# A change to a kernel

A Trainium2 kernel in raw Bass. Each change is traced through the code before it is run; then its result is given, and at the end why.

## The inputs

From the reference program:

~~~python
kernel_name = 'mk_gnn_ffn_d1_gnn_r8_90c850'
~~~

The reference program's inputs, by name, type and shape:

~~~text
x: float32 [1250, 768]
src: int32 [40000]
dst: int32 [40000]
L0_gnn_W1: float32 [768, 768]
L0_gnn_att_src1: float32 [768]
L0_gnn_att_dst1: float32 [768]
L0_gnn_b1: float32 [768]
L0_gnn_W2: float32 [768, 768]
L0_gnn_att_src2: float32 [768]
L0_gnn_att_dst2: float32 [768]
L0_gnn_b2: float32 [768]
L0_ffn_Wqk: float32 [768, 1536]
L0_ffn_bqk: float32 [1536]
L0_ffn_Wv: float32 [3, 768, 256]
L0_ffn_bv: float32 [3, 256]
L0_ffn_conv_w: float32 [256, 1, 3]
L0_ffn_conv_b: float32 [256]
L0_ffn_glob: float32 [4, 256]
L0_ffn_pos_bias: float32 [64, 64]
L0_ffn_Wg1: float32 [768, 32]
L0_ffn_bg1: float32 [32]
L0_ffn_Wg2: float32 [32, 3]
L0_ffn_bg2: float32 [3]
L0_ffn_Wp: float32 [768, 768]
L0_ffn_bp: float32 [768]
~~~

## The kernel

This version passes the check below. Parts that the changes do not touch are left out, as marked.

~~~python
import numpy as np
import concourse.bass as bass
from concourse import mybir
from contextlib import ExitStack
F32 = mybir.dt.float32
F32R = mybir.dt.float32r
BF16 = mybir.dt.bfloat16
FP16 = mybir.dt.float16
I32 = mybir.dt.int32
U16 = mybir.dt.uint16
BYTES = {F32: 4, F32R: 4, I32: 4, BF16: 2, FP16: 2, U16: 2}
ALU = mybir.AluOpType
ACT = mybir.ActivationFunctionType
AX = mybir.AxisListType
N = 1250
E = 40000
D = 768
HEADS = 3
HD = D // HEADS
GATE = 32
T = 125
NT = N // T
P = 128
KC = D // P
HALF = D // 2
HC = HD // P
G = 80
GE = E // G
ET = GE // T
W = 20
WP = (N + W - 1) // W
CTW = N + W
ACT_COLUMNS = 9
SHARES = 6
# ... lines 35 to 40 stand in the diff
NEG_SLOPE = 0.2
FAR = -1e30
ROUND = 12582912.0
WB = HD
WG = WB + GATE
BLOCKS = 3 * HEADS
SPAN = ((0, 418), (418, 416), (834, 416))
BANK = 512
SCALE = HD ** -0.5
TURNED_PARTS = (slice(0, 4), slice(4, NT))
Y_LOADS = (range(0, 1), range(1, 3), range(3, 8), range(8, 9), range(9, 10))
PARTS = ((1, 0), (0, 1), (0, 0))
HIGH_FIRST = ((0, 0), (0, 1), (1, 0))
class Own:
    def __init__(self, eng, sem):
        self.eng, self.sem, self.base, self.n = eng, sem, 0, 0
    def mark(self, ins):
        ins.then_inc(self.sem, 1)
        self.n += 1
    def wait(self):
        self.eng.wait_ge(self.sem, self.base + self.n)
    def done(self, ins):
        self.mark(ins)
        self.wait()
    def enter(self, i, steps):
        kept = (self.base, self.n, steps)
        self.base, self.n = self.base + self.n + i * steps, 0
        return kept
    def leave(self, kept, times):
        base, n, steps = kept
        assert self.n == steps, (self.n, steps)
        self.base, self.n = base, n + times * steps
def program(nc, x, src, dst, gnn, ffn, out):
    ctx = ExitStack()
    with ctx:
# ... lines 76 to 94 left out
        small = sb("small", [P, 8], F32, after("stat"))
        flag = sb("flag", [1, 1], I32, after("small"))
# ... lines 97 to 115 left out
        oh_src = sb("oh_src", [T, RING, ET, OHS], BF16, after("minus_half"))
        oh_win = sb("oh_win", [T, RING, ET, NT * W], BF16, after("oh_src"))
        countsT = sb("countsT", [T, NT, CTW], U16, after("oh_win"))
        iota = sb("iota", [T, NT * W], FP16, after("countsT"))
        bases = sb("bases", [1, G], I32, after("iota"))
# ... lines 121 to 124 left out
        tab_low = sb("tab_low", [T, G, ET, 2], FP16, after("Wraw"))
        tab_win = sb("tab_win", [T, G, ET, 2], FP16, after("tab_low"))
        tab_dst = sb("tab_dst", [T, ET, G], F32, after("tab_win"))
        tab_high = sb("tab_high", [T, ET, G], F32, after("tab_dst"))
        e0 = tensors["H_hi"][0]
        dst_i = sb("dst_i", [G, GE], I32, e0)
        src_i = sb("src_i", [G, GE], I32, e0 + 4096)
        dst_f = sb("dst_f", [G, GE], F32, e0 + 2 * 4096)
        src_high = sb("src_high", [G, GE], F32, e0 + 3 * 4096)
        src_low = sb("src_low", [G, GE], F32, e0 + 4 * 4096)
        rel = sb("rel", [G, GE], F32, e0 + 5 * 4096)
        win = sb("win", [G, GE], F32, e0 + 6 * 4096)
        iota_i = sb("iota_i", [T, NT * W], I32, e0 + 7 * 4096)
        attb = sb("attb", [P, 2, D], F32, e0 + 8 * 4096)
        junk_w = sb("junk_w", [P, D], F32, e0 + 10 * 4096)
        tab_rel = sb("tab_rel", [T, ET, G], F32, tensors["h_raw"][0])
        tab_ok = sb("tab_ok", [T, ET, G], F32, after("tab_rel"))
        tab_to = sb("tab_to", [T, ET, G], F32, tensors["xt_raw"][0])
# ... lines 143 to 208 left out
        PS = ctx.enter_context(nc.psum_tensor("PS", [P, 8, 512], F32))
        def blocks(bank, n):
            return PS[:, bank:bank + (n + 3) // 4, :].rearrange("p b (q c) -> p (b q) c", c=P)[:, 0:n, :]
        def bank(b, rows, cols):
            return PS[0:rows, b, 0:cols]
# ... lines 214 to 228 left out
        onehots_ready, group_counted, window_free = (sem(s) for s in
            ("onehots_ready", "group_counted", "window_free"))
        countsT_filled, countsT_ready = sem("countsT_filled"), sem("countsT_ready")
# ... lines 232 to 239 left out
        LAYER = [{name: sem(f"{name}_{l}") for name in (
            "bias_in", "slope_ready", "asb_turned", "asb_ready", "line_ready", "arg_ready", "exp_ready",
            "probs_ready", "probs_turned", "pt_hi", "pt_lo", "rows_done", "rows_out", "rows_turned",
            "xt_hi", "xt_lo", "msgs_done", "msgs_out")} for l in range(2)]
# ... lines 244 to 270 left out
        def act_first_line(l):
            nc.scalar.wait_ge(LAYER[l]["asb_ready"], 1)
            nc.scalar.wait_ge(LAYER[l]["slope_ready"], 1)
            act_slope_line(l, 0)
        def act_slope_line(l, d):
            L = LAYER[l]
            nc.scalar.activation(prob[:, :], asb[:, :, :].rearrange("p a b -> p (a b)"), ACT.Identity,
                                 bias=ad_slope[:, bass.ds(d, 1)], scale=NEG_SLOPE).then_inc(L["line_ready"], 1)
        def act_exp_edges(l, d):
            L = LAYER[l]
            nc.scalar.wait_ge(L["arg_ready"], d + 1)
            nc.scalar.activation(prob[:, :], prob[:, :], ACT.Exp).then_inc(L["exp_ready"], 1)
        def act_line(l, d):
            nc.scalar.wait_ge(LAYER[l]["probs_turned"], 2 * d)
            act_slope_line(l, d)
            act_exp_edges(l, d)
        def act_probs_high(l, d):
            L = LAYER[l]
            for h, part in enumerate(TURNED_PARTS):
                nc.scalar.wait_ge(L["probs_turned"], 2 * d + 1 + h)
                nc.scalar.activation(PT[0][:, part, :], blocks(0, NT)[0:T, part, 0:T], ACT.Copy).then_inc(L["pt_hi"], 1)
        def act_rows_high(l, d):
            L = LAYER[l]
            if l == 0:
                nc.scalar.wait_ge(L["rows_turned"], d + 1)
                nc.scalar.activation(XT[0][:, :, :], blocks(0, KC)[:, :, 0:T], ACT.Relu).then_inc(L["xt_hi"], 1)
            else:
                nc.scalar.wait_ge(L["rows_turned"], d + 1)
                nc.scalar.activation(xnT[0][:, :, bass.ds(d * T, T)], blocks(row_bank(l, d), KC)[:, :, 0:T], ACT.Copy).then_inc(L["xt_hi"], 1)
        def act_normalise(d):
            nc.scalar.wait_ge(ln_ready, d + 1)
            nc.scalar.activation(xn2[:, :], rows[:, :], ACT.Identity, bias=ln2[:, 3:4], scale=ln2[:, 2:3]).then_inc(xn2_ready, 1)
        def act_messages_next(l, d):
            L = LAYER[l]
            if l == 0:
                nc.scalar.wait_ge(L["msgs_done"], d + 1)
                to = h_next[:, bass.ds(d, 1), :].rearrange("p a d -> p (a d)")
                nc.scalar.activation(to[:, 0:HALF], bank(5, T, HALF), ACT.Copy)
                nc.scalar.activation(to[:, HALF:D], bank(6, T, HALF), ACT.Copy)
                nc.scalar.activation(asd[:, bass.ds(d, 1), :].rearrange("p a b -> p (a b)"), PS[0:T, 6, HALF:HALF + 2], ACT.Copy).then_inc(L["msgs_out"], 1)
        def act_split(s):
            nc.scalar.wait_ge(LAYER[0]["msgs_out"], s + 2)
            nc.scalar.activation(H[0][:, s, :], h_next[:, s, :], ACT.Copy).then_inc(split_hi, 1)
        def act_attention(l):
            L = LAYER[l]
            act = nc.scalar
            if l == 1:
                act_terms(l)
# ... lines 319 to 329 stand in the diff
                act_rows_high(l, 0)
                with act.Fori(1, NT - 2) as d:
                    act_probs_high(l, d + 1)
                    act_line(l, d + 2)
                    act_messages_next(l, d - 1)
                    act_rows_high(l, d)
                act_probs_high(l, NT - 1)
                for d in (NT - 2, NT - 1):
                    act_messages_next(l, d - 1)
                    act_rows_high(l, d)
                act.wait_ge(L["rows_done"], 2 * NT)
                for s in range(NT - 1):
                    act_split(s)
                act_messages_next(l, NT - 1)
                act_split(NT - 1)
            else:
                act_normalise(0)
                act_weight(0)
                with act.Fori(1, NT - 2) as d:
                    act_probs_high(l, d + 1)
                    act_line(l, d + 2)
                    act_rows_high(l, d - 1)
                    act_normalise(d)
                act_probs_high(l, NT - 1)
                for d in (NT - 2, NT - 1):
                    act_rows_high(l, d - 1)
                    act_normalise(d)
        def counts_of(d):
            return counts[:, bass.ds(d, 1), :].rearrange("p a b -> p (a b)")
        def dve_args(l, d, own):
            L, dve, cnt = LAYER[l], nc.vector, counts_of(d)
            ad = asd[:, bass.ds(d, 1), 1:2].rearrange("p a b -> p (a b)")
            src = asb[:, :, :].rearrange("p a b -> p (a b)")
            own.done(dve.tensor_scalar(far[:, :], cnt, 0.0, FAR, ALU.is_equal, ALU.mult))
# ... lines 364 to 366 left out
            own.done(dve.tensor_tensor_reduce(out=junk[:, :], in0=src, in1=far[:, :], scale=1.0, scalar=-3e38, op0=ALU.add, op1=ALU.max, accum_out=stat[:, 0:1]))
            own.done(dve.tensor_scalar(stat[:, 1:2], stat[:, 0:1], ad, None, ALU.add))
            own.mark(dve.scalar_tensor_tensor(stat[:, 2:3], stat[:, 1:2], NEG_SLOPE, stat[:, 1:2], ALU.mult, ALU.max))
            dve.wait_ge(L["line_ready"], d + 1)
            own.done(dve.scalar_tensor_tensor(prob[:, :], src, ad, prob[:, :], ALU.add, ALU.max))
# ... lines 372 to 388 left out
        def dve_rows_out(l, d):
# ... lines 390 to 396 left out
            for h in range(2):
                part = slice(h * HALF, (h + 1) * HALF)
                dve.wait_ge(L["rows_done"], 2 * d + 1 + h)
                dve.scalar_tensor_tensor(rows[:, part], bank(3 + h, T, HALF), rden[:, bass.ds(d, 1)], other[:, part], ALU.mult, ALU.add).then_inc(L["rows_out"], 1)
        def dve_row_stats(d, own):
# ... lines 402 to 409 left out
            dve.tensor_scalar(ln2[:, 1:2], mv2[:, 1:2], LN_EPS, None, ALU.add).then_inc(var_ready, 1)
        STAT_STEPS = 3
        def dve_rows_low(l, d):
            L, dve = LAYER[l], nc.vector
            dve.wait_ge(L["xt_hi"], d + 1)
            src = blocks(row_bank(l, d), KC)[:, :, 0:T]
            if l == 0:
                dve.scalar_tensor_tensor(XT[1][:, :, :], src, 0.0, XT[0][:, :, :].bitcast(F32), ALU.max, ALU.subtract).then_inc(L["xt_lo"], 1)
            else:
                at = bass.ds(d * T, T)
                dve.tensor_tensor(xnT[1][:, :, at], src, xnT[0][:, :, at].bitcast(F32), ALU.subtract).then_inc(L["xt_lo"], 1)
        def dve_slope(l):
            nc.vector.tensor_scalar(ad_slope[:, :], asd[:, :, 1], NEG_SLOPE, None, ALU.mult).then_inc(LAYER[l]["slope_ready"], 1)
        def dve_attention(l, own):
# ... lines 424 to 431 left out
            if l == 0:
# ... lines 433 to 436 left out
                with dve.Fori(1, NT - 2) as d:
# ... lines 438 to 448 left out
            else:
# ... lines 450 to 452 left out
                with dve.Fori(1, NT - 2) as d:
# ... lines 454 to 472 left out
        def pe_attention(l):
# ... lines 474 to 477 left out
            def turn_probs(d):
                pe.wait_ge(L["probs_ready"], d + 1)
                if isinstance(d, int) and d == 0:
                    pe.wait_ge(L["asb_ready"], 1)
                if l == 0 and (not isinstance(d, int) or d >= 2):
                    pe.wait_ge(L["xt_lo"], d - 1)
                for s in range(NT):
                    last = pe.transpose(blocks(0, NT)[0:T, s, 0:T], prob[:, s * T:(s + 1) * T], ident[0:T, 0:T])
                    if s + 1 in (TURNED_PARTS[0].stop, NT):
                        last.then_inc(L["probs_turned"], 1)
            def mix(d):
                pe.wait_ge(L["pt_hi"], 2 * d + 1)
                for h in range(2):
                    if not isinstance(d, int) or d >= 1:
                        pe.wait_ge(L["rows_out"], 2 * d - 1 + h)
                    for n in range(3 * NT):
                        if h == 0 and n == TURNED_PARTS[1].start:
                            pe.wait_ge(L["pt_hi"], 2 * d + 2)
                        if h == 0 and n == 2 * NT:
                            pe.wait_ge(L["pt_lo"], d + 1)
                        (a, b), s = HIGH_FIRST[n // NT], n % NT
                        last = pe.matmul(bank(3 + h, T, HALF), PT[a][:, s, :], H[b][:, s, h * HALF:(h + 1) * HALF], start=(n == 0), stop=(n == 3 * NT - 1))
                    last.then_inc(L["rows_done"], 1)
            def turn_out(d, n):
                src = rows if l == 0 else xn2
                if l == 0:
                    pe.wait_ge(L["rows_out"], 2 * d + 2)
                    pe.wait_ge(L["pt_lo"], n)
                else:
                    pe.wait_ge(xn2_ready, d + 1)
                    if not isinstance(d, int) or d >= 1:
                        pe.wait_ge(L["xt_lo"], d)
                for k in range(KC):
                    last = pe.transpose(blocks(row_bank(l, d), KC)[:, k, 0:T], src[:, k * P:(k + 1) * P], ident[0:T, 0:T])
                last.then_inc(L["rows_turned"], 1)
            def next_messages(d):
# ... lines 514 to 524 stand in the diff
            if l == 1:
                pe.wait_ge(split_dve, NT // 2)
                pe.wait_ge(split_pool, NT // 2)
            mix(0)
            turn_probs(1)
            if l == 0:
                turn_out(0, 2)
                with pe.Fori(1, NT - 1) as d:
                    mix(d)
                    turn_probs(d + 1)
                    next_messages(d - 1)
                    turn_out(d, d + 2)
                mix(NT - 1)
                next_messages(NT - 2)
                turn_out(NT - 1, NT)
                next_messages(NT - 1)
            else:
                mix(1)
                turn_probs(2)
                turn_out(0, 0)
                with pe.Fori(2, NT - 1) as d:
                    mix(d)
                    turn_probs(d + 1)
                    turn_out(d - 1, 0)
                mix(NT - 1)
                turn_out(NT - 2, 0)
                pe_columns("q", 0, range(0, HC))
                turn_out(NT - 1, 0)
        order = []
        for e in range(HEADS):
            if e == 0:
                order += [("q", e, n) for n in range(HC * 3)]
            order += [("k", e, n) for n in range(HC * 3)] + [("v", e, 0)]
            for i in range(NT):
# ... lines 559 to 578 left out
        def pe_columns(kind, e, groups=range(HC * 3)):
            slot = "qk".index(kind)
            nc.tensor.wait_ge(ws_lo, 3 * e + slot + 1)
            for n in groups:
                b = pe_group((kind, e, n))
                c, start, size = column_group(n)
                for m in range(3 * KC):
                    (x_, y_), k = PARTS[m // KC], m % KC
                    last = nc.tensor.matmul(bank(b, P, size), Ws[x_][slot][:, k, c * P:(c + 1) * P], xnT[y_][:, k, start:start + size],
                                            start=(m == 0), stop=(m == 3 * KC - 1))
                last.then_inc(group_done, 1)
        def pe_values(e, i):
# ... lines 591 to 593 left out
            for m in range(3 * KC):
                (x_, y_), k = PARTS[m // KC], m % KC
                last = nc.tensor.matmul(bank(b, T, width), xnT[x_][:, k, i * T:(i + 1) * T], Ws[y_][2][:, k, 0:width], start=(m == 0), stop=(m == 3 * KC - 1))
            last.then_inc(group_done, 1)
        def pe_scores(e, i):
# ... lines 599 to 603 left out
            for j in range(0, width, BANK):
                size = min(BANK, width - j)
                for m in range(3 * HC):
                    (x_, y_), c = PARTS[m // HC], m % HC
                    last = nc.tensor.matmul(bank(j // BANK, T, size), qT[x_][:, c, i * T:(i + 1) * T], kT[y_][:, c, j:j + size], start=(m == 0), stop=(m == 3 * HC - 1))
# ... lines 609 to 617 left out
        def pe_weighted(e, i):
# ... lines 619 to 621 left out
            for m in range(3 * (i + 1)):
                (x_, y_), s = PARTS[m // (i + 1)], m % (i + 1)
                last = nc.tensor.matmul(bank(b, T, HD), pT[x_][:, s, :], vs[y_][:, s, :], start=(m == 0), stop=(m == 3 * (i + 1) - 1))
# ... lines 625 to 632 left out
        def pe_ffn(pe):
            pe_columns("q", 0, range(HC, 2 * HC))
            pe.wait_ge(LAYER[1]["xt_lo"], NT)
# ... lines 636 to 657 left out
        def act_column_group(kind, e, n):
# ... lines 659 to 662 left out
            nc.scalar.activation(to[:, c, start:start + size], bank(6 + u % 2, P, size), ACT.Identity, bias=bias_col(kind, e, c)).then_inc(group_hi, 1)
# ... lines 664 to 672 left out
        def act_values(e, i):
            u = USE["v", e, i]
            nc.scalar.wait_ge(group_done, u + 1)
            nc.scalar.activation(vs[0][:, i, :], bank(6 + u % 2, T, HD), ACT.Copy).then_inc(group_hi, 1)
# ... lines 677 to 724 left out
        def dve_column_group(kind, e, n):
# ... lines 726 to 729 left out
            nc.vector.scalar_tensor_tensor(to[1][:, c, start:start + size], bank(6 + u % 2, P, size), bias_col(kind, e, c),
                                           to[0][:, c, start:start + size].bitcast(F32), ALU.add, ALU.subtract).then_inc(group_free, 1)
# ... lines 732 to 734 left out
        def dve_first_queries(own):
# ... lines 736 to 738 left out
            def queries(groups):
                for n in groups:
# ... lines 741 to 743 left out
                    dve.tensor_scalar(q_raw[:, c, 1 + start:1 + start + size], bank(6 + u % 2, P, size), bias_col("q", 0, c), None, ALU.add).then_inc(group_free, 1)
# ... lines 745 to 749 left out
        def conv_tap(c, tap, own):
            dve, x_ = nc.vector, q_raw[:, c, tap:tap + N]
            if tap == 1:
                own.done(dve.tensor_scalar(pexp[:, :], x_, conv_wc[:, c, 1:2], conv_bc[:, c:c + 1], ALU.mult, ALU.add))
            elif tap == 0:
                own.done(dve.scalar_tensor_tensor(pexp[:, :], x_, conv_wc[:, c, 0:1], pexp[:, :], ALU.mult, ALU.add))
            else:
                dve.scalar_tensor_tensor(pexp[:, :], x_, conv_wc[:, c, 2:3], pexp[:, :], ALU.mult, ALU.add).then_inc(conv_ready, 1)
# ... lines 758 to 785 left out
        def dve_values(e, i):
            u = USE["v", e, i]
            nc.vector.wait_ge(group_hi, HIGH["v", e, i] + 1)
            if e == 0:
                nc.vector.tensor_tensor(gate_h[:, i, :], PS[0:T, 6 + u % 2, HD:WG], bg1_b[:, :], ALU.add)
            nc.vector.tensor_tensor(vs[1][:, i, :], bank(6 + u % 2, T, HD), vs[0][:, i, :].bitcast(F32), ALU.subtract).then_inc(group_free, 1)
        def dve_max(e, i, own):
# ... lines 793 to 795 left out
            own.done(dve.tensor_tensor(s[:, i * T:seen(i)], s[:, i * T:seen(i)], tri[:, :], ALU.add))
# ... lines 797 to 801 left out
        def dve_weighted(e, i, own):
# ... lines 803 to 807 left out
            dve.scalar_tensor_tensor(ys_out[:, m % 2, :], bank(6 + u % 2, T, HD), att_den[:, 2 + r:3 + r],
                                     bv_b[:, e * HD:(e + 1) * HD], ALU.mult, ALU.add).then_inc(group_free, 1)
# ... lines 810 to 814 left out
        def gate_over_sum(to, own):
            dve = nc.vector
            own.done(dve.tensor_tensor(gate_c[:, 0, :], gate_e[:, 0, :], gate_e[:, 1, :], ALU.add))
            own.done(dve.tensor_tensor(gate_c[:, 0, :], gate_c[:, 0, :], gate_e[:, 2, :], ALU.add))
            own.done(dve.reciprocal(gate_c[:, 0, :], gate_c[:, 0, :]))
            return dve.tensor_tensor(to[:, :, :], gate_e[:, :, :], gate_c[:, 0:1, :].to_broadcast([T, HEADS, NT]), ALU.mult)
        def gate_logits(own):
# ... lines 822 to 824 left out
            for e in range(HEADS):
                own.done(dve.tensor_tensor(gate_t[:, :, :], gate_h[:, :, :], wg2_b[:, :, e:e + 1].rearrange("p a b -> p b a").to_broadcast([T, NT, GATE]), ALU.mult))
                own.done(dve.tensor_reduce(gate_e[:, e, :], gate_t[:, :, :], AX.X, ALU.add))
                own.done(dve.tensor_scalar(gate_e[:, e, :], gate_e[:, e, :], bg2_b[:, e:e + 1], None, ALU.add))
            gate_less_max(own)
        def gate_kept(own):
# ... lines 831 to 835 left out
            for e, pair in enumerate(tests):
# ... lines 837 to 840 left out
                own.done(dve.tensor_scalar(gate_scale[:, e, :], gate_c[:, 3, :], -1.0, 1.0, ALU.mult, ALU.add))
# ... lines 842 to 888 left out
        def sp_ffn(sp):
            L = LAYER[1]
            sp.wait_ge(L["probs_ready"], NT)
            with nc.allow_non_contiguous_dma(reason="small tables, a column for each chunk"):
# ... lines 893 to 900 left out
        def _(sp):
            sp.dma_start(dst_i[:, :], dst.rearrange("(g e) -> g e", g=G)).then_inc(edges_in, 16)
            sp.dma_start(src_i[:, :], src.rearrange("(g e) -> g e", g=G)).then_inc(edges_in, 16)
            with nc.allow_non_contiguous_dma(reason="the first destination of each group"):
                sp.dma_start(bases[:, :], dst.rearrange("(o g e) -> o g e", g=G, o=1)[:, :, 0]).then_inc(bases_in, 16)
            xr = x.rearrange("(t p) d -> p t d", p=T)
            rows_in(sp, xall[:, 0:2, :], xr[:, 0:2, :], x_head_in)
            for c in range(KC):
                sp.dma_start(Wraw[:, c, 0:D], gnn[0]["W"][c * P:(c + 1) * P, :]).then_inc(w_in, 16)
            rows_in(sp, xall[:, 2:NT, :], xr[:, 2:NT, :], x_in)
            sp.wait_ge(xn_ready, NT)
            for c in range(KC):
                sp.dma_start(Wraw2[:, c, 0:D], gnn[1]["W"][c * P:(c + 1) * P, :]).then_inc(w2_in, 16)
# ... lines 914 to 990 left out
        def _(pool):
# ... lines 992 to 996 left out
            own.done(pool.iota(iota_i[:, :], pattern=[[1, NT * W]], base=0, channel_multiplier=0))
# ... lines 998 to 1016 left out
            def next_scale(i):
                at = bass.ds(i, 1)
                pool.wait_ge(squares_ready, i - 1)
                own.done(pool.tensor_tensor(varep[:, at], sums[:, at], eps[:, :], ALU.add))
                own.done(pool.tensor_tensor(rstd[:, at], varep[:, at], minus_half[:, 0:1], ALU.pow))
                pool.tensor_tensor(shift[:, at], negmean[:, at], rstd[:, at], ALU.mult).then_inc(rstd_ready, 1)
            turned_rows_low(pool, 1)
            next_scale(2)
            with pool.Fori(1, NT - 2) as i:
                kept = own.enter(i - 1, 2)
                turned_rows_low(pool, i + 1)
                messages_low(pool, i - 1, i)
                next_scale(i + 2)
                own.leave(kept, NT - 3)
            for i in (NT - 2, NT - 1):
                turned_rows_low(pool, i + 1)
                messages_low(pool, i - 1, i)
            messages_low(pool, NT - 1, NT)
            pool.wait_ge(w2_in, 16 * KC)
            pool.wait_ge(att2_in, 32)
            for n in range(ACT_COLUMNS):
                if n >= 2:
                    pool.wait_ge(att2_act, n - 1)
                pool.tensor_tensor(product[:, n % 2, :], Wraw2[:, n // 2, 0:D], attb2[:, n % 2, :], ALU.mult).then_inc(product_ready, 1)
            pool.wait_ge(w2_hi, 1)
            pool.tensor_tensor(Wg[1][:, :, :], Wraw2[:, :, :], Wg[0][:, :, :].bitcast(F32), ALU.subtract).then_inc(w2_lo, 1)
            for s in range(1, NT, 2):
                pool.wait_ge(split_hi, s + 1)
                pool.tensor_tensor(H[1][:, s, :], h_next[:, s, :], H[0][:, s, :].bitcast(F32), ALU.subtract).then_inc(split_pool, 1)
            L = LAYER[1]
            pool.wait_ge(split_dve, NT // 2)
            pool.wait_ge(split_pool, NT // 2)
            pool.memset(half2[:, :], -0.5).then_inc(half_ready, 1)
            pool.wait_ge(L["bias_in"], 16)
            pool.wait_ge(half_ready, 1)
            for d in range(NT):
                pool.wait_ge(x_again, 32 * (d + 1))
                pool.tensor_tensor(x_plus[:, :], x_plus[:, :], bias_b[:, :], ALU.add).then_inc(x_plus_ready, 1)
# ... lines 1055 to 1061 stand in the diff
            for i in range(NT):
                pool.wait_ge(x2_loaded[i // (NT - 1)], 32)
                pool.tensor_tensor(x2_rows(i), x2_rows(i), bp_b[:, :], ALU.add).then_inc(x2_plus, 1)
        def normalise(i):
            nc.scalar.wait_ge(rstd_ready, i if not isinstance(i, int) or i >= 2 else 1)
            nc.scalar.activation(xn[:, :], xall[:, bass.ds(i, 1), :].rearrange("p a d -> p (a d)"), ACT.Identity,
                                 bias=shift[:, bass.ds(i, 1)], scale=rstd[:, bass.ds(i, 1)]).then_inc(xn_ready, 1)
        def squares(i):
            at = bass.ds(i, 1)
            if not isinstance(i, int):
                nc.scalar.wait_ge(squares_ready, i - 2)
            nc.scalar.activation(junk_x[0:T, :], xall[:, at, :].rearrange("p a d -> p (a d)"), ACT.Square, bias=mean_root[:, at], scale=D ** -0.5,
                                 accum_out=sums[:, at]).then_inc(squares_ready, 1)
        def act_rows(i):
            peeled = isinstance(i, int)
            nc.scalar.wait_ge(xn_turned, i + 1)
            if not peeled or i >= 1:
                nc.scalar.wait_ge(h_done, 2 * i)
            nc.scalar.activation(XT[0][:, :, :], blocks(0, KC)[:, :, 0:T], ACT.Copy).then_inc(xt_hi_ready, 1)
            if not peeled or i >= 1:
                act_second_half(i - 1)
                nc.scalar.wait_ge(xt_lo_ready, i)
            nc.scalar.activation(xt_raw[:, :, :], blocks(0, KC)[:, :, 0:T], ACT.Copy).then_inc(xt_raw_ready, 1)
        def message_tile(i):
            return H[0][:, bass.ds(i, 1), :].rearrange("p a d -> p (a d)")
        def act_first_half(i):
            nc.scalar.wait_ge(h_done, 2 * i + 1)
            if not isinstance(i, int) or i >= 1:
                nc.scalar.wait_ge(h_lo_ready, i)
            nc.scalar.activation(h_raw[:, 0:HALF], bank(5, T, HALF), ACT.Copy)
            nc.scalar.activation(message_tile(i)[:, 0:HALF], bank(5, T, HALF), ACT.Copy).then_inc(h_free, 1)
        def act_second_half(i):
            nc.scalar.wait_ge(h_done, 2 * i + 2)
            nc.scalar.activation(h_raw[:, HALF:WX], bank(6, T, WX - HALF), ACT.Copy)
            nc.scalar.activation(message_tile(i)[:, HALF:D], bank(6, T, HALF), ACT.Copy).then_inc(h_hi_ready, 1)
            nc.scalar.activation(asd[:, bass.ds(i, 1), :].rearrange("p a b -> p (a b)"), PS[0:T, 6, HALF:HALF + 2], ACT.Copy).then_inc(h_free, 1)
        @block.scalar
        def _(act):
# ... lines 1100 to 1102 left out
            for b, t in ((0, tab_low), (1, tab_win)):
                for c in range(2):
                    act.activation(t[:, :, :, c].rearrange("p g t -> p t g"), bank(b, T, ET * G).rearrange("p (t g) -> p t g", t=ET), ACT.Copy)
            for b, t in ((2, tab_dst), (3, tab_high)):
                act.activation(t[:, :, :].rearrange("p a b -> p (a b)"), bank(b, T, ET * G), ACT.Copy)
            act.activation(flag[:, :], bank(4, 1, 1), ACT.Copy).then_inc(tables_ready, 1)
# ... lines 1109 to 1122 left out
            with act.Fori(1, NT - 2) as i:
# ... lines 1124 to 1128 left out
                act_rows(i)
                if i + 1 < NT:
                    normalise(i + 1)
                act_first_half(i)
            act_second_half(NT - 1)
            act.wait_ge(countsT_ready, 1)
            column = 0
            for d in range(NT):
                if d >= 2:
                    act.wait_ge(ct_turned, d - 1)
                act.activation(ct_f[:, d % 2, :, :], countsT[:, :, d * T:(d + 1) * T], ACT.Copy).then_inc(ct_conv, 1)
                if d == 0:
                    act_terms(0)
                    act_first_line(0)
                if d == 3:
                    act_exp_edges(0, 0)
                while column < min(ACT_COLUMNS, (d - 1) * ACT_COLUMNS // (NT - 2)):
                    act.wait_ge(product_ready, column + 1)
                    c, a = column // 2, column % 2
                    act.activation(product[:, a, :], product[:, a, :], ACT.Copy, accum_out=Wraw2[:, c, D + a:D + a + 1]).then_inc(att2_act, 1)
                    column += 1
            act_attention(0)
            act_attention(1)
            act_ffn(act)
            for i in range(1, NT):
                scale(i)
                last_high(i)
        def onehots(g, buf):
            for hot, n, tab in ((oh_src, OHS, tab_low), (oh_win, NT * W, tab_win)):
                last = nc.vector.tensor_tensor(hot[:, buf, :, :].rearrange("p t (n c) -> p t n c", c=2),
                                               iota[:, 0:n].rearrange("p (o n c) -> p o n c", o=1, c=2).to_broadcast([T, ET, n // 2, 2]),
                                               tab[:, bass.ds(g, 1), :, :].rearrange("p g t (o c) -> p (g t) o c", o=1).to_broadcast([T, ET, n // 2, 2]), ALU.is_equal)
            last.then_inc(onehots_ready, 1)
# ... lines 1162 to 1175 stand in the diff
            own.done(nc.vector.tensor_scalar(src_high[:, :], src_high[:, :], ROUND, ROUND, ALU.add, ALU.subtract))
            own.mark(nc.vector.scalar_tensor_tensor(src_low[:, :], src_high[:, :], -float(T), src_i[:, :], ALU.mult, ALU.add))
            own.done(nc.vector.tensor_scalar(rel[:, :], dst_f[:, :], dst_f[:, 0:1], None, ALU.subtract))
            own.mark(nc.vector.scalar_tensor_tensor(win[:, :], src_high[:, :], float(W), rel[:, :], ALU.mult, ALU.add))
            own.mark(nc.vector.tensor_reduce(small[0:G, 1:2], rel[:, :], AX.X, ALU.max))
            own.done(nc.vector.tensor_reduce(small[0:G, 2:3], rel[:, :], AX.X, ALU.min))
            own.done(nc.vector.tensor_scalar(small[0:G, 3:4], small[0:G, 1:2], float(W - 1), None, ALU.is_gt))
            nc.vector.scalar_tensor_tensor(small[0:G, 4:5], small[0:G, 2:3], 0.0, small[0:G, 3:4], ALU.is_lt, ALU.add).then_inc(edge_rows_ready, 1)
            dve.wait_ge(x_head_in, 32)
            for i in range(2):
                for h in range(2):
                    last = nc.vector.bn_stats(bn[:, i, h, :], xall[:, i, h * HALF:(h + 1) * HALF])
            own.done(last)
            for i in range(2):
                last = nc.vector.bn_aggr(mv[:, i, :], bn[:, i, :, :])
            own.done(last)
            own.mark(nc.vector.tensor_scalar(negmean[:, 0:2], mv[:, :, 0], -1.0, None, ALU.mult))
            nc.vector.tensor_scalar(varep[:, 0:2], mv[:, :, 1], LN_EPS, None, ALU.add).then_inc(stats_ready, 1)
            dve.wait_ge(w_in, 16 * KC)
            dve.wait_ge(att_in, 32)
            for c in range(KC):
                for a in range(2):
                    own.done(nc.vector.tensor_tensor_reduce(out=junk_w[:, :], in0=Wraw[:, c, 0:D], in1=attb[:, a, :], scale=1.0, scalar=0.0,
                                                            op0=ALU.mult, op1=ALU.add, accum_out=Wraw[:, c, D + a:D + a + 1]))
            nc.vector.memset(small[:, 5:6], 0.0).then_inc(att_cols_ready, 1)
            dve.wait_ge(consts_ready, 3)
            dve.wait_ge(countsT_filled, 1)
            dve.wait_ge(tables_ready, 1)
            dve.wait_ge(bases_in, 16)
            spread = dve.value_load(flag[0:1, 0:1], min_val=0, max_val=2 * G)
            with dve.If(spread == 0):
                def add_and_fill(i, b, fill=True):
                    q = i * PER_TILE + b
# ... lines 1209 to 1215 stand in the diff
                with dve.Fori(0, NT - 1) as i:
                    for b in range(PER_TILE):
                        add_and_fill(i, b)
                for b in range(PER_TILE):
                    add_and_fill(NT - 1, b, fill=b + LAG < PER_TILE)
            with dve.Else():
                own_counts = Own(dve, dve_counts)
                dve.wait_ge(h_lo_ready, NT)
                own_counts.mark(nc.vector.tensor_scalar(tab_rel[:, :, :], tab_dst[:, :, :], float(W), None, ALU.add))
                with dve.Fori(0, WP) as w:
                    own_counts.wait()
                    kept = own_counts.enter(w, 6)
                    own_counts.done(nc.vector.tensor_scalar(tab_rel[:, :, :], tab_rel[:, :, :], float(-W), None, ALU.add))
                    own_counts.done(nc.vector.tensor_scalar(tab_ok[:, :, :], tab_rel[:, :, :], float(W - 1), None, ALU.is_le))
                    own_counts.done(nc.vector.scalar_tensor_tensor(tab_ok[:, :, :], tab_rel[:, :, :], 0.0, tab_ok[:, :, :], ALU.is_ge, ALU.mult))
                    own_counts.done(nc.vector.scalar_tensor_tensor(tab_to[:, :, :], tab_high[:, :, :], float(W), tab_rel[:, :, :], ALU.mult, ALU.add))
                    own_counts.done(nc.vector.scalar_tensor_tensor(tab_to[:, :, :], tab_to[:, :, :], 1.0, tab_ok[:, :, :], ALU.add, ALU.mult))
# ... lines 1233 to 1245 stand in the diff
            def attention_column(n):
                c, a = n // 2, n % 2
                own.done(nc.vector.tensor_tensor_reduce(out=junk_x[:, :], in0=Wraw2[:, c, 0:D], in1=attb2[:, a, :], scale=1.0, scalar=0.0,
                                                        op0=ALU.mult, op1=ALU.add, accum_out=Wraw2[:, c, D + a:D + a + 1]))
            dve.memset(stat[:, 7:8], 0.0).then_inc(LAYER[0]["msgs_out"], 1)
            dve.wait_ge(h_free, 2 * NT + 2)
            dve_slope(0)
            put_counts(dve, 0)
            dve.wait_ge(counts_ready, 1)
            dve_args(0, 0, own)
            put_counts(dve, 1)
            put_counts(dve, 2)
            dve_numerators(0, 0, own)
            dve.wait_ge(w2_in, 16 * KC)
            dve.wait_ge(att2_in, 32)
            for d in range(3, NT):
                put_counts(dve, d)
                if d < 3 + 2 * KC - ACT_COLUMNS:
                    attention_column(ACT_COLUMNS + d - 3)
            dve.memset(stat[:, 6:7], 0.0).then_inc(att2_dve, 1)
            dve_attention(0, own)
            for s in range(0, NT, 2):
                dve.wait_ge(split_hi, s + 1)
                nc.vector.tensor_tensor(H[1][:, s, :], h_next[:, s, :], H[0][:, s, :].bitcast(F32), ALU.subtract).then_inc(split_dve, 1)
            dve_attention(1, own)
            dve_ffn(dve, own)
            for i in range(NT):
                if i + 1 < NT:
                    turned_low(i + 1)
                dve.wait_ge(proj_done, i + 1)
                dve.wait_ge(x2_plus, i + 1)
                if i >= 2:
                    dve.wait_ge(out_stored[i % 2], 32 * (i // 2))
                b = 4 + 2 * (i % 2)
                dve.tensor_tensor(out_sb[:, i % 2, :], PS[0:T, b:b + 2, :].rearrange("p b c -> p (b c)")[:, 0:D], x2_rows(i), ALU.add).then_inc(out_ready, 1)
        @block.tensor
        def _(pe):
            pe.wait_ge(consts_ready, 3)
            pe.wait_ge(edge_rows_ready, 1)
            for b, rows in enumerate((src_low, win, dst_f, src_high)):
                for t in range(ET):
                    nc.tensor.transpose(PS[0:T, b, t * G:(t + 1) * G], rows[:, t * T:(t + 1) * T], ident[0:G, 0:G])
            nc.tensor.matmul(bank(4, 1, 1), small[0:G, 4:5], ones[0:G, 0:1], start=True, stop=True).then_inc(edge_rows_turned, 1)
            def turn_rows(i):
                pe.wait_ge(xn_ready, i + 1)
                if not isinstance(i, int) or i >= 1:
                    pe.wait_ge(xt_raw_ready, i)
                for k in range(KC):
                    last = nc.tensor.transpose(blocks(0, KC)[:, k, 0:T], xn[:, k * P:(k + 1) * P], ident[0:T, 0:T])
                last.then_inc(xn_turned, 1)
            def messages(i, part=0, parts=1):
                todo = [(h, n) for h in range(2) for n in range(3 * KC)]
                size = len(todo) // parts
                for h, n in todo[part * size:(part + 1) * size]:
                    if (h, n) == (0, 0):
                        pe.wait_ge(w_lo_ready, 2)
                        pe.wait_ge(xt_hi_ready, i + 1)
                    if n == 0:
                        pe.wait_ge(h_free, 2 * i + 1 + h)
                    if (h, n) == (0, 2 * KC):
                        pe.wait_ge(xt_lo_ready, i + 1)
                    lo, hi = ((0, HALF), (HALF, WX))[h]
                    (a, b), k = HIGH_FIRST[n // KC], n % KC
                    last = nc.tensor.matmul(bank(5 + h, T, hi - lo), XT[a][:, k, :], Wg[b][:, k, lo:hi], start=(n == 0), stop=(n == 3 * KC - 1))
                    if n == 3 * KC - 1:
                        last.then_inc(h_done, 1)
            def count(q, buf):
# ... lines 1313 to 1319 stand in the diff
            with pe.If(spread == 0):
                def count_and_multiply(i, last=False):
                    for b in range(PER_TILE):
                        count(i * PER_TILE + b, b % RING)
                        if b == PER_TILE - 2 and not last:
                            turn_rows(i + 1)
                        if b >= PER_TILE - SHARES:
                            messages(i, b - (PER_TILE - SHARES), SHARES)
                turn_rows(0)
                with pe.Fori(0, NT - 1) as i:
                    count_and_multiply(i)
                count_and_multiply(NT - 1, last=True)
            with pe.Else():
                turn_rows(0)
                with pe.Fori(0, NT - 1) as i:
                    messages(i)
# ... lines 1336 to 1344 stand in the diff
                pe.wait_ge(ct_conv, d + 1)
                if d == 1:
                    pe.wait_ge(LAYER[0]["asb_ready"], 1)
                if d >= 2:
                    pe.wait_ge(counts_ready, d - 1)
                for s in range(NT):
                    last = nc.tensor.transpose(blocks(3 * (1 - d % 2), NT)[0:T, s, 0:T], ct_f[:, d % 2, s, :], ident[0:T, 0:T])
                last.then_inc(ct_turned, 1)
            pe.wait_ge(counts_ready, NT)
            pe_attention(0)
            pe_attention(1)
            pe_ffn(pe)
            def project(i):
                pe.wait_ge(yt_lo, i + 1)
                if i >= 2:
                    pe.wait_ge(out_ready, i - 1)
                b = 4 + 2 * (i % 2)
                to = PS[0:T, b:b + 2, :].rearrange("p b c -> p (b c)")
                for slot in range(3):
                    for m in range(3 * KC):
                        (x_, y_), k = PARTS[m // KC], m % KC
                        last = pe.matmul(to[:, slot * WB:(slot + 1) * WB], yT[x_][:, i % 2, k, :], Ws[y_][slot][:, k, 0:WB], start=(m == 0), stop=(m == 3 * KC - 1))
                last.then_inc(proj_done, 1)
            pe.wait_ge(ws_lo, BLOCKS + 3)
            pe.wait_ge(group_free, len(USE))
            for i in range(NT):
                if i + 1 < NT:
                    turn_last(i + 1)
                project(i)
_INS = ("x", "src", "dst", "L0_gnn_W1", "L0_gnn_att_src1", "L0_gnn_att_dst1", "L0_gnn_b1", "L0_gnn_W2", "L0_gnn_att_src2",
        "L0_gnn_att_dst2", "L0_gnn_b2", "L0_ffn_Wqk", "L0_ffn_bqk", "L0_ffn_Wv", "L0_ffn_bv", "L0_ffn_conv_w", "L0_ffn_conv_b",
        "L0_ffn_glob", "L0_ffn_pos_bias", "L0_ffn_Wg1", "L0_ffn_bg1", "L0_ffn_Wg2", "L0_ffn_bg2", "L0_ffn_Wp", "L0_ffn_bp")
def kernel(**inputs):
    import numpy as _np
    import concourse.bacc as _bacc
# ... lines 1380 to 1388 left out
    gnn = [{"W": a[f"L0_gnn_W{l}"], "as": a[f"L0_gnn_att_src{l}"], "ad": a[f"L0_gnn_att_dst{l}"], "b": a[f"L0_gnn_b{l}"]} for l in (1, 2)]
# ... lines 1390 to 1392 left out
~~~

## The check

Each version is built for the chip and then run in the instruction-level simulator with its race detector on. The run must end, and the outputs must be finite and agree with the reference within bounds. A version can fail by a data race, a semaphore race, a deadlock, NaN or inf, wrong values, a read of memory that it has not written, or a refusal by the build. The simulator fills memory that was never written with NaN and refuses most reads of bytes that still belong to an earlier tile.

## Change 1, to the kernel above

~~~diff
--- before.py
+++ after.py
@@ -35,6 +35,7 @@
 PER_TILE = G // NT
 OHS = T + T % 2
 RING = 4
+WINDOW_BANKS = (2, 3, 4, 7)
 LAG = RING - 1
 WX = D + 2
 LN_EPS = 1e-5
@@ -319,11 +320,13 @@
                 act_first_line(l)
                 act_exp_edges(l, 0)
             act_probs_high(l, 0)
-            act_line(l, 1)
+            act.wait_ge(L["probs_turned"], 2)
+            act_slope_line(l, 1)
             if l == 0:
                 act.wait_ge(att2_act, ACT_COLUMNS)
                 act.wait_ge(att2_dve, 1)
                 act.activation(Wg[0][:, :, :], Wraw2[:, :, :], ACT.Copy).then_inc(w2_hi, 1)
+            act_exp_edges(l, 1)
             act_probs_high(l, 1)
             act_line(l, 2)
             if l == 0:
@@ -514,11 +517,13 @@
                 if l == 1:
                     return
                 pe.wait_ge(w2_lo, 1)
-                pe.wait_ge(L["xt_lo"], d + 1)
+                pe.wait_ge(L["xt_hi"], d + 1)
                 pe.wait_ge(L["msgs_out"], d + 1)
                 for h, (lo, hi) in enumerate(((0, HALF), (HALF, WX))):
                     for n in range(3 * KC):
-                        (a, b), k = PARTS[n // KC], n % KC
+                        if (h, n) == (0, 2 * KC):
+                            pe.wait_ge(L["xt_lo"], d + 1)
+                        (a, b), k = HIGH_FIRST[n // KC], n % KC
                         last = pe.matmul(bank(5 + h, T, hi - lo), XT[a][:, k, :], Wg[b][:, k, lo:hi], start=(n == 0), stop=(n == 3 * KC - 1))
                 last.then_inc(L["msgs_done"], 1)
             turn_probs(0)
@@ -1055,7 +1060,7 @@
                 pool.wait_ge(var_ready, d + 1)
                 own.done(pool.tensor_tensor(ln2[:, 2:3], ln2[:, 1:2], half2[:, :], ALU.pow))
                 pool.tensor_tensor(ln2[:, 3:4], ln2[:, 0:1], ln2[:, 2:3], ALU.mult).then_inc(ln_ready, 1)
-                if d == 0:
+                if d == NT // 2:
                     pool_weight(pool, 0)
             pool_ffn(pool)
             pool.wait_ge(bp_in, 16)
@@ -1162,14 +1167,14 @@
         def add_window(dve, q, buf, start):
             dve.wait_ge(group_counted, q + 1)
             cols = countsT[:, :, bass.ds(start, W)]
-            nc.vector.tensor_tensor(cols, bank(3 + buf % 2, T, NT * W).rearrange("p (a b) -> p a b", a=NT), cols, ALU.add).then_inc(window_free, 1)
+            nc.vector.tensor_tensor(cols, bank(WINDOW_BANKS[buf % RING], T, NT * W).rearrange("p (a b) -> p a b", a=NT), cols, ALU.add).then_inc(window_free, 1)
         def put_counts(dve, d):
             dve.wait_ge(ct_turned, d + 1)
             nc.vector.tensor_copy(counts[:, d, :].rearrange("p (a b) -> p a b", a=NT), blocks(3 * (1 - d % 2), NT)[0:T, :, 0:T]).then_inc(counts_ready, 1)
         @block.vector
         def _(dve):
             own = Own(dve, dve_own)
-            nc.vector.memset(small[:, 0:1], 0.0).then_inc(window_free, 2)
+            nc.vector.memset(small[:, 0:1], 0.0).then_inc(window_free, RING)
             dve.wait_ge(edges_in, 32)
             own.mark(nc.vector.tensor_copy(dst_f[:, :], dst_i[:, :]))
             own.done(nc.vector.tensor_scalar(src_high[:, :], src_i[:, :], -(T - 1) / 2, 1.0 / T, ALU.add, ALU.mult))
@@ -1209,7 +1214,7 @@
                     start = dve.value_load(bases[0:1, bass.ds(q, 1)], min_val=0, max_val=N - 1)
                     if fill:
                         onehots(q + LAG, (b + LAG) % RING)
-                    dve.wait_ge(window_free, q + 2)
+                    dve.wait_ge(window_free, q + RING)
                     add_window(dve, q, b, start)
                 for q in range(LAG):
                     onehots(q, q)
@@ -1233,13 +1238,13 @@
                     for c in range(2):
                         last = nc.vector.tensor_scalar(tab_win[:, :, :, c].rearrange("p g t -> p t g"), tab_to[:, :, :], -1.0, None, ALU.add)
                     own_counts.mark(last)
-                    with dve.Fori(0, G // 2) as j:
+                    with dve.Fori(0, G // RING) as j:
                         own_counts.wait()
-                        for b in range(2):
-                            onehots(j * 2 + b, b)
-                        for b in range(2):
-                            q = w * G + j * 2 + b
-                            dve.wait_ge(window_free, q + 2)
+                        for b in range(RING):
+                            onehots(j * RING + b, b)
+                        for b in range(RING):
+                            q = w * G + j * RING + b
+                            dve.wait_ge(window_free, q + RING)
                             add_window(dve, q, b, w * W)
                     own_counts.leave(kept, WP)
             nc.vector.memset(small[:, 0:1], 0.0).then_inc(countsT_ready, 1)
@@ -1313,7 +1318,7 @@
                 pe.wait_ge(onehots_ready, q + 1)
                 pe.wait_ge(window_free, q + 1)
                 for t in range(ET):
-                    last = nc.tensor.matmul(bank(3 + buf % 2, T, NT * W), oh_src[:, buf, t, 0:T], oh_win[:, buf, t, :], start=(t == 0), stop=(t == ET - 1))
+                    last = nc.tensor.matmul(bank(WINDOW_BANKS[buf % RING], T, NT * W), oh_src[:, buf, t, 0:T], oh_win[:, buf, t, :], start=(t == 0), stop=(t == ET - 1))
                 last.then_inc(group_counted, 1)
             pe.wait_ge(tables_ready, 1)
             spread = pe.value_load(flag[0:1, 0:1], min_val=0, max_val=2 * G)
@@ -1336,9 +1341,9 @@
                     turn_rows(i + 1)
                 messages(NT - 1)
                 with pe.Fori(0, WP) as w:
-                    with pe.Fori(0, G // 2) as j:
-                        for b in range(2):
-                            count(w * G + j * 2 + b, b)
+                    with pe.Fori(0, G // RING) as j:
+                        for b in range(RING):
+                            count(w * G + j * RING + b, b)
             pe.wait_ge(h_free, 2 * NT + 2)
             pe_terms(0)
             for d in range(NT):
~~~

### Trace

1. Hunks in order.
 - Constant `WINDOW_BANKS = (2, 3, 4, 7)`.
 - `act_attention`: line 1 is split into slope and exp, with the `Wg[0]` copy between them. It touches `prob`, `line_ready`, `arg_ready`, `exp_ready`, `w2_hi`.
 - `next_messages`: second wait becomes `xt_hi`, the `xt_lo` wait moves to (h, n) = (0, 12), and the order is `HIGH_FIRST`. Banks 5, 6.
 - Pool: `pool_weight(pool, 0)` moves from d = 0 to d = 5.
 - `add_window`: banks 3, 4 become 2, 3, 4, 7. The initial `window_free` is 4 instead of 2.
 - Spread 0 path: wait is `q + RING`.
 - Else path: loops of 4, `G // RING` = 20.
 - `count`: same bank table. PE Else: loops of 4.

2. ACT line 1. `act_line` was `wait_ge(probs_turned, 2)`, slope, exp, and all three remain. The question is whether the copy between them can wait on something needing exp 1. `att2_act` is ACT's own and reaches 9: at d = 9 the bound is min(9, 8*9//8) = 9. `att2_dve` is incremented by `dve.memset(stat[:, 6:7], 0.0)` before `dve_attention(0, own)`. Neither needs exp 1. `prob` keeps its writers in the same order on ACT, and DVE's update between them is gated by `line_ready` d+1 and ends in `arg_ready`. For l = 1 the sequence is unchanged. Closed.

3. `next_messages`. The term order becomes hi·hi, hi·lo, lo·hi in (XT, Wg). With `HIGH_FIRST`, a indexes XT, so `XT[1]` is first used at n = 12 = 2*KC, where `xt_lo` d+1 is waited. At h = 1 that wait has already passed on the in-order queue. n = 0..11 reads `XT[0]`, covered by `xt_hi` d+1. `w2_lo` is still waited for `Wg[1]`, and `w2_lo` follows `w2_hi`. The three product pairs are the same set as `PARTS`.
 `turn_out(d)` then overwrites banks 0-1, which DVE reads for `xt_lo` d. That wait has been met inside `next_messages(d-1)`. The next write of XT needs `rows_turned` d+1, issued by PE after these matmuls, and the Trainium skill says matmuls complete in program order. Closed.

4. Pool move. `pool_weight` body is left out. The printed consumer is `pe_columns("q", 0, ...)`, waiting on `ws_lo`, which PE reaches only after `mix(NT - 1)` of layer 1. ACT calls `act_weight(0)` before its loop. Pool at d = 5 therefore has its producer ahead of it, and no printed line between d = 0 and d = 5 needs `ws_lo`. Closed on the printed lines.

5. Ring arithmetic. `window_free` = 4 + adds completed. `count(q)` waits q+1, so adds ≥ q−3, that is adds 0..q−4. The previous user of the bank is q−4 (PER_TILE = 8, a multiple of 4). At q = 0..3 the initial 4 suffices; at q = 4, add 0 is done; at q = 79, adds 0..75 are done. DVE's wait `q + RING` means adds 0..q−1, so the updates of `countsT` stay serial. The one-hot buffer (q+3)%4 was used by count q−1, and DVE has waited for `group_counted` q in the preceding `add_window`. Closed.

6. Else path. Four one-hot sets go into buffers 0..3. The previous four counts were all waited for by the adds before. q = w*80 + 4j + b on both engines, and 20 * 4 = 80. With PE waiting `onehots_ready` q+1, four are filled before the adds begin, so no cycle appears. Closed.

7. New banks at the start. Bank 2 first holds the transposed `dst_f`, read by ACT into `tab_dst`. `flag`'s activation comes later on ACT and increments `tables_ready`, which PE waits for before counting. Bank 7 has no earlier printed PE writer. An output of 200 fp32 is 800 bytes, inside one bank.

8. New banks during counting. `turn_rows` uses `blocks(0, KC)`: (6+3)//4 = 2 banks, 0 and 1. `messages` uses 5 and 6. Banks 2 and 7 are disjoint from both, so nothing inside the loop collides. Closed.

9. New banks at the end. After the loops PE runs `pe.wait_ge(h_free, 2 * NT + 2)` and `pe_terms(0)`. What orders DVE's last reads before this? `count(79)` guarantees adds 0..75 only. Window 76 has b = 4, buf % 4 = 0, so bank 2; 77, 78, 79 lie in 3, 4, 7. `h_free`'s last increments come from ACT copies of banks 5 and 6, which wait on `h_done`, `h_lo_ready` and the row chain; no printed link comes from DVE's adds 76 to 79. So on entry to `pe_terms(0)`, DVE may still have to read bank 2 (q = 76) and the others.

10. Does the following count transpose have that gap? It waits `ct_conv` d+1; ACT gives it after `act.wait_ge(countsT_ready, 1)`, which DVE increments after every add. So d = 0 on banks 3-5 is ordered after the adds, and so are later ones. `pe_terms(0)` comes before this wait, so it alone lacks the cover.

11. Which banks does `pe_terms` write? Its body is left out. Printed evidence: the transpose loop has `if d == 1: pe.wait_ge(LAYER[0]["asb_ready"], 1)` exactly before its first write to `blocks(0, NT)`, banks 0, 1, 2; d = 0 writes 3-5 without that wait. `turn_probs(0)` also waits `asb_ready` before writing `blocks(0, NT)`. So the terms sit within banks 0-2 until ACT has copied them to `asb`. `asb` flattened matches `prob`, whose slices run to NT*T = 1250 fp32 columns, 5000 bytes per partition; that needs three 2 KiB banks, so bank 2 is included if it is produced in one pass, as the single `asb_turned` / `asb_ready` pair suggests.

12. Could `pe_terms` contain a wait on the adds? Among the printed semaphores, only `countsT_ready` or what follows it would cover them. With windows in 3 and 4 the older banks needed no such wait, and the `h_free` wait right before the call supplies `asd`. The hidden lines could still hold one; this cannot be settled from the page.

13. Weighing. The index arithmetic, ring depth and reorderings close. The riskiest new access is the DVE read of bank 2 for window 76 against the PE write of the attention terms. Nothing printed orders them, and the Trainium skill says a TensorE write and a VectorE read of one bank and quadrant collide. The finding depends on the inferred bank use of `pe_terms`. The forecast is a data race on PSUM bank 2.

Verdict before the run: it fails with a data race (chance of passing: 33 in 100).

### Result

The version failed with a data race.

~~~text
PsumBankConflict: PSUM bank conflict (core 0): PE WRITE(PS) and the earlier DVE READ(PS) both use PSUM bank 2, partitions 0-31, and nothing orders them: the earlier instruction is DVE instruction #281 and engine PE is only synchronized with DVE instructions through #280.
Prior Instruction I-1866 : DVE TensorTensor out=[dt.uint16@countsT_79_set:R[DVE_tmp_1869][[12700, 125], [1270, 10], [1, 20]]] in=[dt.float32@PS_set+1024:[[4096, 125], [1, 200]], dt.uint16@countsT_79_set:R[DVE_tmp_1869][[12700, 125], [1270, 10], [1, 20]]] op=AluOpType.add  update:S[window_free]++1
Current Instruction I-3595 :  PE Matmult out=[dt.float32@PS_set+1024:[[4096, 125], [1, 125]]] in=[dt.float32@ident_49_set:[[128, 125], [1, 125]], dt.float32@asd_52_set+16:[[20, 125], [0, 125]]] start_tensor_calc=True stop_tensor_calc=True is_transpose=True tile_size=(128, 128) tile_position=(0, 0) 
~~~

## Trying a fix

Step 9 found this fault. The DVE add of instruction #281 reads bank 2 (`PS_set+1024`); the PE transpose of `asd` writes it after `h_free`. A repair needs PE to wait for the last adds. `countsT_ready` follows all of them in both branches, whereas `window_free` totals differ.

~~~diff
--- before.py
+++ after.py
@@ -1346,4 +1346,5 @@
                             count(w * G + j * RING + b, b)
             pe.wait_ge(h_free, 2 * NT + 2)
+            pe.wait_ge(countsT_ready, 1)
             pe_terms(0)
             for d in range(NT):
~~~

The memset behind `countsT_ready` follows every `add_window` on DVE, so its increment orders all reads of banks 2, 3, 4 and 7 before `pe_terms(0)`. Every count that those adds need is already issued by PE, so no cycle forms. No count changes. The remaining risk is a hidden fault later, chiefly the moved `pool_weight` call, whose body and memory use are left out. Chance of passing: 85 in 100.

The patched version passed the check.

The pass bears out the missing order between DVE's adds and `pe_terms(0)`; the patched version was not run on a chip. The new wait cures the fault. It gives up any overlap of the terms with adds 77 to 79, although the message needed only add 76 ordered. Where `spread` is 0, a PE wait for `window_free` at 81 in that branch would cover add 76. The moved `pool_weight` call drew no objection, but no run tested it alone.

## Why change 1 failed

What the wait in `count(79)` leaves open is narrowed by PE's `onehots_ready` wait: it proves `onehots(79)`, which DVE issues just before add 76, so that add is likely the first one unproved.

With windows in banks 3 and 4 the terms did not meet them.

A chip can give wrong results if the two overlap: the PSUM page says such accesses are not arbitrated and the read mostly returns wrong data. Whether they overlap was not tried.

The trace in hindsight. The "only" in step 12 is too strong: a wait for `window_free` at 84 would also cover all 80 adds where `spread` is 0. Step 9 decided the case and holds. Steps 11 and 12 rested on the left-out body of `pe_terms`; the message shows the PE write in bank 2 and no ordering wait. Step 4 also leaned on left-out code, the body of `pool_weight`; the patched version keeps that move and passed. Step 10's finding, that the later count transposes are covered through `ct_conv`, agrees with the repair being placed only before `pe_terms(0)`.

To carry over. When a ring of PSUM banks is widened into banks another phase also uses, find the last reads of the ring that its own semaphore leaves unproved, and check that the next access to each added bank by another engine is ordered, directly or through other waits, after the last of those reads in that bank.
